# A change to a kernel

A Trainium2 kernel in raw Bass. Each change is traced through the code before it is run; then its result is given, and at the end why.

## The inputs

From the reference program:

~~~python
kernel_name = 'mk_conv_preact_d1_conv_nchw128_108dbe'
_drawn_inputs = setup_inputs
def setup_inputs(seed: int = 0):
    np.random.seed(seed)
    _w = jnp.asarray
    def _rec_inputs():
        import jax
        import jax.numpy as jnp
        _gk = jax.random.key(seed)
        x = -7.109e-05 + 0.9999 * jax.random.normal(jax.random.fold_in(_gk, 1), (8, 128, 256, 256), jnp.float32)
        return x
    x = _rec_inputs()
    def _L0_conv_setup():
        import jax, jax.numpy as jnp
        import numpy as np
        EPS = 1e-06
        key = jax.random.key(seed)
        kx, kw, kb = jax.random.split(key, 3)
        C = 128
        x = jax.random.normal(kx, (8, C, 256, 256), dtype=jnp.float32)
        W = jax.random.normal(kw, (C, C), dtype=jnp.float32) * (1.0 / np.sqrt(C))
        b = jax.random.normal(kb, (C,), dtype=jnp.float32) * 0.01
        return {'x': x, 'W': W, 'b': b}
    _L0_conv_all = _L0_conv_setup()
    _L0_conv_in = {k: v for k, v in _L0_conv_all.items() if k in ('W', 'b', )}
    del _L0_conv_all
    return {
        "x": x,
        "L0_conv_W": _L0_conv_in["W"],
        "L0_conv_b": _L0_conv_in["b"],
    }
def setup_inputs(seed=0):
    import zlib
    import numpy as np
    out = dict(_drawn_inputs(seed))
    spreads = {}
    factors = {'L0_conv_b': 8.0}
    for name, (base, spread) in spreads.items():
        noise = np.random.default_rng([zlib.crc32(name.encode()), seed]).standard_normal(out[name].shape)
        drawn = base * np.exp(spread * noise) if base else spread * noise
        out[name] = jnp.asarray(drawn.astype(out[name].dtype))
    for name, factor in factors.items():
        out[name] = (out[name] * factor).astype(out[name].dtype)
    return out
~~~

## The kernel

This version passes the check below. Lines that stand in the diff are not repeated here, as marked.

~~~python
import numpy as np
import concourse.bass as bass
from concourse import mybir
from contextlib import ExitStack
F32 = mybir.dt.float32
BF16 = mybir.dt.bfloat16
ALU = mybir.AluOpType
ACT = mybir.ActivationFunctionType
AXIS_X = mybir.AxisListType.X
P = 128
GROUPS = 32
GN_EPS = 1e-5
NORM_EPS = 1e-6
TINY = 1e-30
SLOT = 1024
CHUNK = 256
TILES = 4
SPLIT = 4
BANK = 512
COPIES = 32 // SPLIT
# ... lines 21 to 27 stand in the diff
LAG_OUT = 9
LAG_STORE = 10
# ... lines 30 to 36 stand in the diff
    piece = row % 32 // SPLIT
    parts = {
        "ident": np.eye(P),
        "group_avg": (row[:, None] // per == row[None] // per) / per,
# ... lines 41 to 46 stand in the diff
    for k in range(SPLIT):
# ... lines 48 to 53 stand in the diff
    sets = slots // SPLIT
# ... lines 55 to 71 stand in the diff
        def ps(name, shape):
            return ctx.enter_context(nc.psum_tensor(name, shape, F32))
        def sem(name):
            return ctx.enter_context(nc.semaphore(name))
        kept = sb("kept", [P, KEPT, SLOT])
        stream = sb("stream", [P, STREAM_RING, SLOT])
        stats_in = sb("stats_in", [P, STATS_RING, SLOT])
        squares = sb("squares", [P, 2, SLOT])
        scaled = sb("scaled", [P, 2, SLOT])
        unused = sb("unused", [P, 2, SLOT], BF16)
        const_sb = sb("const_sb", [P, sum(CONST_COLS.values())])
        pick_sb = sb("pick_sb", [P, SPLIT * TILES], BF16)
# ... lines 84 to 91 stand in the diff
        gate_shift = sb("gate_shift", [P, 1])
        out_shift = sb("out_shift", [P, 1])
        sum_sq = sb("sum_sq", [P, CHUNK])
        var = sb("var", [P, CHUNK])
        root = sb("root", [P, CHUNK])
        approx = sb("approx", [P, CHUNK])
        miss = sb("miss", [P, CHUNK])
        piece = sb("piece", [P, CHUNK], BF16)
        pieces = sb("pieces", [P, 2, CHUNK], BF16)
        factor = sum_sq
        sums_ps = ps("sums_ps", [P, 2, 2, CHUNK])
        small_ps = sums_ps[:, 0, 0, :]
        factor_ps = ps("factor_ps", [P, SLOT])
        proj_ps = ps("proj_ps", [P, 2, SLOT])
        at, col = {}, 0
        for name, n in CONST_COLS.items():
            at[name] = const_sb[:, col:col + n]
            col += n
        w_in = scaled[:, 0, 0:P]
        w_centred = scaled[:, 0, P:2 * P]
        pivot = bn[:, 0, 1:2]
        neg_mean, inv_std, mean, gate_new = (new_scalars[:, i:i + 1] for i in range(4))
        consts_loaded = sem("consts_loaded")
        kept_loaded = [sem(f"kept_loaded{i}") for i in range(KEPT)]
        kept_stored = [sem(f"kept_stored{i}") for i in range(KEPT)]
        stream_loaded = [sem(f"stream_loaded{i}") for i in range(STREAM_RING)]
        stream_stored = [sem(f"stream_stored{i}") for i in range(STREAM_RING)]
        stats_loaded = [sem(f"stats_loaded{i}") for i in range(STATS_RING)]
        w_sum_ready = sem("w_sum_ready")
        w_centred_ready = sem("w_centred_ready")
        w_turned = sem("w_turned")
        w_ready = sem("w_ready")
        bn_done = sem("bn_done")
        act_done = sem("act_done")
        gn_step = sem("gn_step")
        group_mean_done = sem("group_mean_done")
        group_var_done = sem("group_var_done")
        gn_root_done = sem("gn_root_done")
        norm_scalars_set = sem("norm_scalars_set")
        gate_shift_set = sem("gate_shift_set")
        out_shift_set = sem("out_shift_set")
        normed = sem("normed")
        squared = sem("squared")
        summed = sem("summed")
        factors_spread = sem("factors_spread")
        scaled_done = sem("scaled_done")
        projected = sem("projected")
        gated = sem("gated")
        finished = sem("finished")
        sum_sq_done = sem("sum_sq_done")
        var_sum_done = sem("var_sum_done")
        var_done = sem("var_done")
        root_done = sem("root_done")
        root_sq_done = sem("root_sq_done")
        root_eps_done = sem("root_eps_done")
        approx_done = sem("approx_done")
        miss_done = sem("miss_done")
        miss_scaled = sem("miss_scaled")
        miss_squared = sem("miss_squared")
        factor_done = sem("factor_done")
        piece_a_done = sem("piece_a_done")
# ... lines 153 to 158 stand in the diff
        def wait_apart(eng, semaphore, value):
            eng.wait_ge(semaphore, value)
            if not isinstance(value, int):
                eng.sem_inc(wait_passed, 1)
        def place(s):
            return kept[:, s, :] if s < KEPT else stream[:, (s - KEPT) % STREAM_RING, :]
        def steps(own, before, nxt):
            return range(slots if own or nxt else LAG_STORE)
        def behind(step, lag, own, before, nxt=False):
            s = step - lag
            return s % slots if (before if s < 0 else own if s < slots else nxt) else None
        def set_behind(step, lag, b, own, before):
            if (step - lag) % SPLIT or behind(step, lag, own, before) is None:
                return None
# ... lines 173 to 182 stand in the diff
                eng.wait_ge(stats_loaded[k], (n * stats_uses[k] + i // STATS_RING + 1) * 16)
                return stats_in[:, k, :]
            eng.wait_ge(kept_loaded[i - streamed], (n + 1) * 16)
            return kept[:, i - streamed, :]
        def over_periods(eng, period):
            period(-1, own=False, before=False, nxt=True)
            period(0, own=True, before=False, nxt=batches > 1)
            if batches > 2:
                with eng.Fori(1, batches - 1) as b:
                    period(b, own=True, before=True, nxt=True)
            if batches > 1:
                period(batches - 1, own=True, before=True, nxt=False)
            period(batches, own=False, before=True, nxt=False)
        block = ctx.enter_context(nc.Block())
        @block.sync
        def _(sp):
            sp.dma_start(const_sb[:, :], const).then_inc(consts_loaded, 16)
            sp.dma_start(pick_sb[:, :], pick).then_inc(consts_loaded, 16)
            sp.dma_start(w_in, w).then_inc(consts_loaded, 16)
            sp.dma_start(bias_sb[:, :], bias).then_inc(consts_loaded, 16)
            def columns(s):
                return slice(s * SLOT, (s + 1) * SLOT)
            def at_batch(array, b, s):
# ... lines 206 to 222 stand in the diff
                    if not first:
# ... lines 224 to 229 stand in the diff
                        wait_apart(sp, finished, b * slots + step - LAG_STORE + 1)
                        b_of = b if step >= LAG_STORE else b - 1
                        sp.dma_start(at_batch(out, b_of, s), place(s)).then_inc(done, 16)
                    s = step + LEAD
                    if own and KEPT <= s < slots:
                        k, turn = (s - KEPT) % STREAM_RING, (s - KEPT) // STREAM_RING
                        if before or turn:
                            wait_apart(sp, stream_stored[k], (b * uses[k] + turn) * 16)
# ... lines 238 to 245 stand in the diff
            for k in range(STREAM_RING):
                wait_apart(sp, stream_stored[k], batches * uses[k] * 16)
        @block.gpsimd
# ... lines 249 to 257 stand in the diff
                            wait_apart(pool, gn_step, (batch + 1) * GN_STEPS)
                            if own:
                                wait_apart(pool, normed, batch * slots)
                            nc.gpsimd.tensor_copy(norm_scalars[:, :], new_scalars[:, 0:2]).then_inc(norm_scalars_set, 1)
                            wait_apart(pool, norm_scalars_set, batch + 1)
                        if s >= KEPT:
                            k, turn = (s - KEPT) % STREAM_RING, (s - KEPT) // STREAM_RING
                            wait_apart(pool, stream_loaded[k], (batch * uses[k] + turn + 1) * 16)
                        nc.gpsimd.tensor_scalar(place(s), place(s), norm_scalars[:, 0:1], norm_scalars[:, 1:2],
                                                ALU.add, ALU.mult).then_inc(normed, 1)
# ... lines 268 to 273 stand in the diff
                                wait_apart(pool, finished, b * slots)
                            nc.gpsimd.tensor_copy(out_shift[:, :], mean).then_inc(out_shift_set, 1)
                            wait_apart(pool, out_shift_set, b + 1)
                        wait_apart(pool, gated, b * slots + step - LAG_OUT + 1)
                        nc.gpsimd.tensor_scalar(place(s), place(s), 1.0, out_shift[:, 0:1],
                                                ALU.mult, ALU.add).then_inc(finished, 1)
            over_periods(pool, period)
# ... lines 281 to 323 stand in the diff
            over_periods(act, period)
        @block.vector
        def _(dve):
            dve.wait_ge(consts_loaded, 64)
            nc.vector.reduce_sum(w_sum[:, :], w_in, AXIS_X).then_inc(w_sum_ready, 1)
            dve.wait_ge(w_sum_ready, 1)
            nc.vector.tensor_scalar(w_sum[:, :], w_sum[:, :], 1.0 / P, None, ALU.mult).then_inc(w_sum_ready, 1)
            dve.wait_ge(w_sum_ready, 2)
# ... lines 332 to 338 stand in the diff
                    instruction.then_inc(gn_step, 1)
                    dve.wait_ge(gn_step, n * GN_STEPS + done[0])
# ... lines 341 to 358 stand in the diff
                    then(nc.vector.tensor_scalar(cell(6), cell(4), pivot, None, ALU.add))
                elif part == 1:
                    dve.wait_ge(group_mean_done, n + 1)
                    then(nc.vector.tensor_scalar(cell(7), cell(6), small_ps[:, 0:1], None, ALU.subtract))
                    then(nc.vector.scalar_tensor_tensor(out=cell(7), in0=cell(7), scalar=cell(7), in1=cell(5),
                                                        op0=ALU.mult, op1=ALU.subtract))
                elif part == 2:
                    dve.wait_ge(group_var_done, n + 1)
                    then(nc.vector.tensor_scalar(cell(8), small_ps[:, 1:2], 0.0, GN_EPS, ALU.max, ALU.add))
                else:
                    dve.wait_ge(gn_root_done, n + 1)
                    then(nc.vector.reciprocal(cell(10), cell(9)))
                    then(nc.vector.scalar_tensor_tensor(out=cell(11), in0=cell(8), scalar=cell(10), in1=cell(9),
                                                        op0=ALU.mult, op1=ALU.add))
                    then(nc.vector.tensor_scalar(cell(11), cell(11), 0.5, None, ALU.mult))
                    if not isinstance(n, int) or n > 0:
                        dve.wait_ge(out_shift_set, n)
                    then(nc.vector.tensor_scalar(neg_mean, small_ps[:, 0:1], -1.0, None, ALU.mult))
                    then(nc.vector.tensor_copy(mean, small_ps[:, 0:1]))
                    then(nc.vector.tensor_scalar(gate_new, cell(11), bias_sb[:, 0:1], None, ALU.add))
# ... lines 379 to 384 stand in the diff
                            return
                        count = b * slots + step - LAG_FACTOR
                        dve.wait_ge(factors_spread, count + 1)
                        if before or s >= 2:
                            dve.wait_ge(projected, count - 1)
                        nc.vector.tensor_tensor(scaled[:, s % 2, :], place(s), factor_ps[:, :], ALU.mult)\
                            .then_inc(scaled_done, 1)
                    def gate():
                        if (s := behind(step, LAG_OUT, own, before)) is None:
                            return
                        if s == 0:
                            if before:
                                dve.wait_ge(gated, b * slots)
                            nc.vector.tensor_copy(gate_shift[:, :], gate_new).then_inc(gate_shift_set, 1)
                            dve.wait_ge(gate_shift_set, b + 1)
# ... lines 400 to 422 stand in the diff
                            .then_inc(var_sum_done, 1)
# ... lines 424 to 429 stand in the diff
                        nc.vector.scalar_tensor_tensor(out=miss[:, :], in0=miss[:, :], scalar=-0.5, in1=approx[:, :],
                                                       op0=ALU.mult, op1=ALU.mult).then_inc(miss_scaled, 1)
                    if (ready := set_behind(step, LAG_FIT, b, own, before)) is not None:
                        dve.wait_ge(factor_done, ready)
                        dve.wait_ge(piece_a_done, ready)
# ... lines 435 to 450 stand in the diff
            pe.wait_ge(consts_loaded, 64)
            pe.wait_ge(w_centred_ready, 1)
            nc.tensor.matmul(small_ps[:, 0:P], w_centred, at["ident"], start=True, stop=True).then_inc(w_turned, 1)
            pe.wait_ge(w_ready, 1)
            def spread(b, step, s):
                if s % SPLIT == 0:
                    pe.wait_ge(pieces_done, b * sets + (step - LAG_SPREAD) // SPLIT + 1)
                if step != LAG_SPREAD or not isinstance(b, int) or b > 0:
                    pe.wait_ge(scaled_done, b * slots + step - LAG_SPREAD)
                for t in range(TILES):
                    j = s % SPLIT * TILES + t
                    mm = nc.tensor.matmul(factor_ps[:, t * CHUNK:(t + 1) * CHUNK], pick_sb[:, j:j + 1].to_broadcast([P, P]),
                                          pieces[:, s // SPLIT % 2, :],
                                          start=True, stop=True)
                mm.then_inc(factors_spread, 1)
            def sums(b, s, before):
                pe.wait_ge(squared, b * slots + s + 1)
                if s % SPLIT == 0 and (before or s >= 2 * SPLIT):
                    pe.wait_ge(var_sum_done, b * sets + s // SPLIT - 1)
                k = s % SPLIT
                rows = at["sum_rows"][:, 32 * k:32 * k + 32]
                for which, data in enumerate((place(s), squares[:, s % 2, :])):
                    for t in range(TILES):
                        mm = nc.tensor.matmul(sums_of(s)[32 * t:32 * t + 32, which, :], rows,
                                              data[:, t * CHUNK:(t + 1) * CHUNK],
                                              start=(which == 0 and k == 0), stop=(which == 1 and k == SPLIT - 1),
                                              skip_group_check=True)
                mm.then_inc(summed, 1)
            def project(b, step, s):
                count = b * slots + step - LAG_FACTOR
                pe.wait_ge(scaled_done, count + 1)
                if step >= LAG_FACTOR + 2 or not isinstance(b, int) or b > 0:
                    pe.wait_ge(gated, count - 1)
                for h in range(0, SLOT, BANK):
                    mm = nc.tensor.matmul(proj_ps[:, s % 2, h:h + BANK], w_t[:, :], scaled[:, s % 2, h:h + BANK],
                                          start=True, stop=True)
                mm.then_inc(projected, 1)
            def period(b, own, before, nxt):
                for step in steps(own, before, nxt):
                    if (s := behind(step, LAG_SPREAD, own, before)) is not None:
                        spread(b, step, s)
                    if (s := behind(step, LAG_FACTOR, own, before)) is not None:
                        project(b, step, s)
                    if own:
                        sums(b, step, before)
                    if nxt and step == GN_STEP:
                        pe.wait_ge(gn_step, (b + 1) * GN_STEPS + 9)
                        nc.tensor.matmul(small_ps[:, 0:1], at["group_avg"], gn[:, 6:7], start=True, stop=True)\
                            .then_inc(group_mean_done, 1)
                    if nxt and step == GN_STEP + 1:
                        pe.wait_ge(gn_step, (b + 1) * GN_STEPS + 11)
                        nc.tensor.matmul(small_ps[:, 1:2], at["group_avg"], gn[:, 7:8], start=True, stop=True)\
                            .then_inc(group_var_done, 1)
            over_periods(pe, period)
def kernel(x, L0_conv_W, L0_conv_b):
    import concourse.bacc as bacc
    from concourse.bass_utils import run_bass_kernel_spmd
    batches, channels, height, width = x.shape
    const, pick = constants(channels)
    arrays = {
        "x": np.ascontiguousarray(x).reshape(batches, channels, height * width),
        "w": np.ascontiguousarray(L0_conv_W),
        "bias": np.ascontiguousarray(L0_conv_b).reshape(channels, 1),
        "const": const,
        "pick": pick,
    }
    nc = bacc.Bacc("TRN2", target_bir_lowering=False, num_devices=1)
    args = [nc.dram_tensor(k, a.shape, mybir.dt.from_np(a.dtype), kind="ExternalInput").ap() for k, a in arrays.items()]
    out = nc.dram_tensor("out", arrays["x"].shape, F32, kind="ExternalOutput").ap()
    norm_gate_kernel(nc, *args, out)
    result = run_bass_kernel_spmd(nc, [arrays], core_ids=[0])
    return result.results[0]["out"].reshape(x.shape)
~~~

## The check

Each version is built for the chip and then run in the instruction-level simulator with its race detector on. The run must end, and the outputs must be finite and agree with the reference within bounds. A version can fail by a data race, a semaphore race, a deadlock, NaN or inf, wrong values, a read of memory that it has not written, or a refusal by the build. The simulator fills memory that was never written with NaN and refuses most reads of bytes that still belong to an earlier tile. The race detector takes semaphore waits and drains, with what follows from them, as order. Queue order serves between TensorE's matmuls and transposes, except in the row-tile case below; on another engine it does not order a compute instruction's write after an earlier compute instruction's read, whatever the distance. It also counts as data races, when nothing orders them, two engines on one PSUM bank and 32-partition quadrant, reads included; two matmuls from different row tiles of one tiling mode into one bank and quadrant; and two Pool instructions in which different Q7 cores both read or both write the same 16 partitions, the cores being counted from each operand's start partition. A wait on an engine's compute instruction covers its earlier compute instructions. Most reads of SBUF or PSUM bytes last written under another tensor's name are refused, padding included.

## Change 1, to the kernel above

~~~diff
--- before.py
+++ after.py
@@ -21,7 +21,10 @@
 KEPT = 26
 STREAM_RING = 14
 STATS_RING = 4
-DVE_SHARE = 4
+STATS_ALL = [6] * 7 + [3] * 6 + [2] * 2
+STATS_DVE = [2, 1] * 3 + [2] + [0] * 8
+FIRST_ALL = [6, 6, 4] * 4
+FIRST_DVE = [4, 3, 3] * 4
 LAG_VAR, LAG_ROOT, LAG_FIT, LAG_PIECES = 4, 5, 6, 7
 LAG_SPREAD = 7
 LAG_FACTOR = 8
@@ -30,7 +33,7 @@
 NORM_LEAD = 1
 LEAD = 3
 STATS_LEAD = 2
-CONST_COLS = {"ident": P, "group_avg": P, "sum_rows": SPLIT * 32, "minus_bc": 1, "minus_c": 1}
+CONST_COLS = {"ident": P, "group_avg": P, "sum_rows": SPLIT * 32, "minus_bc": 1, "minus_c": 1, "norm_eps": 1}
 def constants(channels):
     per = channels // GROUPS
     row = np.arange(P)
@@ -41,6 +44,7 @@
         "sum_rows": np.tile(np.arange(32)[None] % SPLIT == np.arange(SPLIT)[:, None], (P, 1, 1)).reshape(P, -1),
         "minus_bc": -((piece == 1) | (piece == 2)).astype(np.float32)[:, None],
         "minus_c": -(piece == 2).astype(np.float32)[:, None],
+        "norm_eps": np.full((P, 1), NORM_EPS),
     }
     const = np.concatenate([parts[k].astype(np.float32) for k in CONST_COLS], axis=1)
     pick = np.zeros((P, SPLIT, TILES), np.float32)
@@ -48,6 +52,28 @@
         for t in range(TILES):
             pick[(row // 32 == t) & (row % SPLIT == k) & (piece < 3), k, t] = 1.0
     return const, pick.reshape(P, -1).astype(mybir.dt.np(BF16))
+def plan_statistics(takes, takes_dve):
+    begun = []
+    for k, (count, dve) in enumerate(zip(takes, takes_dve)):
+        passes = 2 * (count - dve)
+        steps = [k * SPLIT + p * SPLIT // passes for p in range(passes)]
+        for p in range(0, passes, 2):
+            begun.append((steps[p] + 0.5, "act", steps[p:p + 2]))
+        for d in range(dve):
+            step = k * SPLIT + (0 if k == 0 and d == 0 else SPLIT - 1 - d * SPLIT // dve)
+            begun.append((step, "dve", [step]))
+    begun.sort()
+    return Plan(begun)
+class Plan:
+    def __init__(self, begun):
+        self.engine = [engine for _, engine, _ in begun]
+        self.begin = [steps[0] for _, _, steps in begun]
+        self.steps = [steps for _, _, steps in begun]
+        self.index = [self.engine[:i].count(e) for i, e in enumerate(self.engine)]
+        self.bn_slots, self.act_slots = self.engine.count("dve"), self.engine.count("act")
+    def at(self, step, engine):
+        return [(i, p) for i, steps in enumerate(self.steps) if self.engine[i] == engine
+                for p, t in enumerate(steps) if t == step]
 def norm_gate_kernel(nc, x, w, bias, const, pick, out):
     batches, _, pixels = x.shape
     slots = pixels // SLOT
@@ -55,17 +81,16 @@
     streamed = slots - KEPT
     uses = [len(range(k, streamed, STREAM_RING)) for k in range(STREAM_RING)]
     stats_uses = [len(range(k, streamed, STATS_RING)) for k in range(STATS_RING)]
-    bn_slots = slots // DVE_SHARE
-    act_slots = slots - bn_slots
-    bn_pixels, act_pixels = bn_slots * SLOT, act_slots * SLOT
     assert slots * SLOT == pixels
-    early = 28
-    early_items = early * 3 // 2
-    late_steps = slots - early - 5
-    stats_step = [i * 2 // 3 if i < early_items else early + (i - early_items) * late_steps // (slots - early_items)
-                  for i in range(slots)]
-    def stats_items(step):
-        return [i for i in range(slots) if stats_step[i] == step]
+    plan = plan_statistics(STATS_ALL, STATS_DVE)
+    first_plan = plan_statistics(FIRST_ALL, FIRST_DVE)
+    assert len(plan.begin) == len(first_plan.begin) == slots
+    def bn_before(n):
+        return 0 if isinstance(n, int) and n == 0 else n * plan.bn_slots + (first_plan.bn_slots - plan.bn_slots)
+    def act_before(n):
+        if isinstance(n, int) and n == 0:
+            return 0
+        return n * (2 * plan.act_slots) + 2 * (first_plan.act_slots - plan.act_slots)
     with ExitStack() as ctx:
         def sb(name, shape, dt=F32):
             return ctx.enter_context(nc.sbuf_tensor(name, shape, dt))
@@ -84,8 +109,8 @@
         w_t = sb("w_t", [P, P])
         bias_sb = sb("bias_sb", [P, 1])
         w_sum = sb("w_sum", [P, 1])
-        bn = sb("bn", [P, 2 * bn_slots, 6])
-        act_sums = sb("act_sums", [P, 2, act_slots])
+        bn = sb("bn", [P, 2 * max(plan.bn_slots, first_plan.bn_slots), 6])
+        act_sums = sb("act_sums", [P, 2, max(plan.act_slots, first_plan.act_slots)])
         gn = sb("gn", [P, 16])
         new_scalars = sb("new_scalars", [P, 4])
         norm_scalars = sb("norm_scalars", [P, 2])
@@ -153,6 +178,7 @@
         rest_done = sem("rest_done")
         piece_b_done = sem("piece_b_done")
         pieces_done = sem("pieces_done")
+        SUM_SQ_AFTER = 2
         wait_passed = sem("wait_passed")
         GN_STEPS = 19
         GN_STEP = slots - 4
@@ -173,10 +199,6 @@
             return b * sets + (step - lag) // SPLIT + 1
         def sums_of(s):
             return sums_ps[:, s // SPLIT % 2, :, :]
-        def is_bn(i):
-            return i % DVE_SHARE == 0
-        def act_index(i):
-            return i - i // DVE_SHARE - 1
         def wait_stats_data(eng, n, i):
             if i < streamed:
                 k = i % STATS_RING
@@ -206,17 +228,17 @@
                 if isinstance(b, int):
                     return array[b, :, columns(s)]
                 return array[bass.ds(b, 1), :, columns(s)].rearrange("a c n -> (a c) n")
-            def load_stats(n, i, first):
+            def load_stats(n, i, of, first):
                 if i < streamed:
                     k = i % STATS_RING
                     last = i - STATS_RING
-                    if last >= 0 and is_bn(last):
-                        wait_apart(sp, bn_done, n * bn_slots + last // DVE_SHARE + 1)
+                    if last >= 0 and of.engine[last] == "dve":
+                        wait_apart(sp, bn_done, bn_before(n) + (of.index[last] + 1))
                     elif last >= 0:
-                        wait_apart(sp, act_done, 2 * (n * act_slots + act_index(last) + 1))
+                        wait_apart(sp, act_done, act_before(n) + 2 * (of.index[last] + 1))
                     elif not first:
-                        wait_apart(sp, bn_done, n * bn_slots)
-                        wait_apart(sp, act_done, 2 * n * act_slots)
+                        wait_apart(sp, bn_done, bn_before(n))
+                        wait_apart(sp, act_done, act_before(n))
                     sp.dma_start(stats_in[:, k, :], at_batch(x, n, KEPT + i)).then_inc(stats_loaded[k], 16)
                 else:
                     s = i - streamed
@@ -224,6 +246,7 @@
                         wait_apart(sp, kept_stored[s], n * 16)
                     sp.dma_start(kept[:, s, :], at_batch(x, n, s)).then_inc(kept_loaded[s], 16)
             def period(b, own, before, nxt):
+                of = plan if own else first_plan
                 for step in steps(own, before, nxt):
                     if (s := behind(step, LAG_STORE, own, before)) is not None:
                         done = kept_stored[s] if s < KEPT else stream_stored[(s - KEPT) % STREAM_RING]
@@ -238,8 +261,9 @@
                         sp.dma_start(stream[:, k, :], at_batch(x, b, s)).then_inc(stream_loaded[k], 16)
                     if nxt:
                         for ahead in range(STATS_LEAD + 1) if step == 0 else [STATS_LEAD]:
-                            for i in stats_items(step + ahead):
-                                load_stats(b + 1, i, not own)
+                            for i, begin in enumerate(of.begin):
+                                if begin == step + ahead:
+                                    load_stats(b + 1, i, of, first=not own)
             over_periods(sp, period)
             for k in range(KEPT):
                 wait_apart(sp, kept_stored[k], batches * 16)
@@ -249,9 +273,6 @@
         def _(pool):
             def period(b, own, before, nxt):
                 for step in steps(own, before, nxt):
-                    if (fit := set_behind(step, LAG_FIT, b, own, before)) is not None:
-                        wait_apart(pool, miss_scaled, fit)
-                        nc.gpsimd.tensor_tensor(miss[:, :], miss[:, :], approx[:, :], ALU.mult).then_inc(miss_squared, 1)
                     if (s := behind(step, -NORM_LEAD, own, before, nxt)) is not None:
                         batch = b if step + NORM_LEAD < slots else b + 1
                         if s == 0:
@@ -268,6 +289,8 @@
                     if (of_root := set_behind(step, LAG_ROOT, b, own, before)) is not None:
                         wait_apart(pool, root_sq_done, of_root)
                         nc.gpsimd.tensor_tensor(miss[:, :], var[:, :], miss[:, :], ALU.subtract).then_inc(miss_done, 1)
+                        wait_apart(pool, miss_scaled, of_root)
+                        nc.gpsimd.tensor_tensor(miss[:, :], miss[:, :], approx[:, :], ALU.mult).then_inc(miss_squared, 1)
                     if (s := behind(step, LAG_OUT, own, before)) is not None:
                         if s == 0:
                             if before:
@@ -281,43 +304,47 @@
         @block.scalar
         def _(act):
             act.wait_ge(consts_loaded, 64)
-            def stats(n, i):
-                data = wait_stats_data(act, n, i)
-                a = act_index(i)
-                if i == 1:
-                    act.wait_ge(bn_done, n * bn_slots + 1)
-                for which, function in enumerate((ACT.Identity, ACT.Square)):
-                    before = 2 * (n * act_slots + a) + which
-                    if not isinstance(n, int) or before >= 2:
-                        act.wait_ge(act_done, before - 1)
-                    nc.scalar.activation(unused[:, which, :], data, function, bias=pivot, scale=-1.0,
-                                         accum_out=act_sums[:, which, a:a + 1]).then_inc(act_done, 1)
+            def statistics(n, step, of, count):
+                for i, which in todo[:count]:
+                    data = wait_stats_data(act, n, i)
+                    a = of.index[i]
+                    if a == 0 and which == 0:
+                        act.wait_ge(bn_done, bn_before(n) + 1)
+                    done = 2 * a + which
+                    if not isinstance(n, int) or n > 0 or done >= 2:
+                        act.wait_ge(act_done, act_before(n) + (done - 1))
+                    nc.scalar.activation(unused[:, which, :], data, (ACT.Identity, ACT.Square)[which], bias=pivot,
+                                         scale=-1.0, accum_out=act_sums[:, which, a:a + 1]).then_inc(act_done, 1)
+                del todo[:count]
+            todo = []
             def period(b, own, before, nxt):
+                of = plan if own else first_plan
                 for step in steps(own, before, nxt):
-                    if (done := set_behind(step, LAG_ROOT, b, own, before)) is not None:
-                        act.wait_ge(var_done, done)
-                        nc.scalar.activation(root[:, :], var[:, :], ACT.Sqrt).then_inc(root_done, 1)
-                    if (pieces_of := set_behind(step, LAG_PIECES, b, own, before)) is not None:
-                        act.wait_ge(rest_done, pieces_of)
+                    if nxt:
+                        todo.extend(of.at(step, "act"))
+                    if (done := set_behind(step, LAG_PIECES, b, own, before)) is not None:
+                        act.wait_ge(rest_done, done)
                         nc.scalar.copy(piece[:, :], factor[:, :]).then_inc(piece_b_done, 1)
                     if own:
                         act.wait_ge(normed, b * slots + step + 1)
                         if before or step >= 2:
                             act.wait_ge(summed, b * slots + step - 1)
                         nc.scalar.activation(squares[:, step % 2, :], place(step), ACT.Square).then_inc(squared, 1)
-                    if done is not None:
+                    if (done := set_behind(step, LAG_ROOT, b, own, before)) is not None:
+                        act.wait_ge(var_done, done)
+                        nc.scalar.activation(root[:, :], var[:, :], ACT.Sqrt).then_inc(root_done, 1)
                         act.wait_ge(root_done, done)
+                        nc.scalar.add(approx[:, :], root[:, :], at["norm_eps"]).then_inc(root_eps_done, 1)
                         nc.scalar.activation(miss[:, :], root[:, :], ACT.Square).then_inc(root_sq_done, 1)
-                    if (fit := set_behind(step, LAG_FIT, b, own, before)) is not None:
-                        act.wait_ge(factor_done, fit)
+                    if (done := set_behind(step, LAG_FIT, b, own, before)) is not None:
+                        statistics(b + 1, step, of, 1)
+                        act.wait_ge(factor_done, done)
                         nc.scalar.copy(piece[:, :], factor[:, :]).then_inc(piece_a_done, 1)
-                    if (of_var := set_behind(step, LAG_VAR, b, own, before)) is not None:
+                    if (done := set_behind(step, LAG_VAR, b, own, before)) is not None:
+                        statistics(b + 1, step, of, SUM_SQ_AFTER)
                         act.wait_ge(summed, b * slots + step)
                         nc.scalar.activation(sum_sq[:, :], sums_of(step - LAG_VAR)[:, 0, :], ACT.Square).then_inc(sum_sq_done, 1)
-                    if nxt:
-                        for i in stats_items(step):
-                            if not is_bn(i):
-                                stats(b + 1, i)
+                    statistics(b + 1, step, of, len(todo))
                     if nxt and step == GN_STEP + 2:
                         act.wait_ge(gn_step, (b + 1) * GN_STEPS + 12)
                         nc.scalar.activation(gn[:, 9:10], gn[:, 8:9], ACT.Sqrt).then_inc(gn_root_done, 1)
@@ -332,7 +359,7 @@
             nc.vector.tensor_scalar(w_centred, w_in, w_sum[:, 0:1], None, ALU.subtract).then_inc(w_centred_ready, 1)
             dve.wait_ge(w_turned, 1)
             nc.vector.tensor_copy(w_t[:, :], small_ps[:, 0:P]).then_inc(w_ready, 1)
-            def gn_scalars(n, part):
+            def gn_scalars(n, part, of):
                 done = [(0, 9, 11, 12)[part]]
                 def then(instruction):
                     done[0] += 1
@@ -341,18 +368,19 @@
                 def cell(i, m=1):
                     return gn[:, i:i + m]
                 if part == 0:
-                    total = bn_pixels + act_pixels
-                    wait_apart(dve, bn_done, (n + 1) * bn_slots)
-                    then(nc.vector.bn_aggr(cell(0, 2), bn[:, :, :].rearrange("p a b -> p (a b)")))
-                    dve.wait_ge(act_done, (n + 1) * 2 * act_slots)
-                    then(nc.vector.reduce_sum(cell(2, 2), act_sums[:, :, :], AXIS_X))
+                    total = slots * SLOT
+                    bn_part = of.bn_slots / slots
+                    wait_apart(dve, bn_done, bn_before(n) + of.bn_slots)
+                    then(nc.vector.bn_aggr(cell(0, 2), bn[:, 0:2 * of.bn_slots, :].rearrange("p a b -> p (a b)")))
+                    dve.wait_ge(act_done, act_before(n) + 2 * of.act_slots)
+                    then(nc.vector.reduce_sum(cell(2, 2), act_sums[:, :, 0:of.act_slots], AXIS_X))
                     then(nc.vector.tensor_scalar(cell(2, 2), cell(2, 2), 1.0 / total, None, ALU.mult))
                     then(nc.vector.tensor_scalar(cell(4), cell(0), pivot, None, ALU.subtract))
                     then(nc.vector.scalar_tensor_tensor(out=cell(5), in0=cell(4), scalar=cell(4), in1=cell(1),
                                                         op0=ALU.mult, op1=ALU.add))
-                    then(nc.vector.scalar_tensor_tensor(out=cell(4), in0=cell(4), scalar=bn_pixels / total, in1=cell(2),
+                    then(nc.vector.scalar_tensor_tensor(out=cell(4), in0=cell(4), scalar=bn_part, in1=cell(2),
                                                         op0=ALU.mult, op1=ALU.subtract))
-                    then(nc.vector.scalar_tensor_tensor(out=cell(5), in0=cell(5), scalar=bn_pixels / total, in1=cell(3),
+                    then(nc.vector.scalar_tensor_tensor(out=cell(5), in0=cell(5), scalar=bn_part, in1=cell(3),
                                                         op0=ALU.mult, op1=ALU.add))
                     then(nc.vector.scalar_tensor_tensor(out=cell(5), in0=cell(4), scalar=cell(4), in1=cell(5),
                                                         op0=ALU.mult, op1=ALU.subtract))
@@ -379,6 +407,7 @@
                     then(nc.vector.reciprocal(inv_std, cell(11)))
                     assert done[0] == GN_STEPS
             def period(b, own, before, nxt):
+                of = plan if own else first_plan
                 for step in steps(own, before, nxt):
                     def scale():
                         if (s := behind(step, LAG_FACTOR, own, before)) is None:
@@ -400,23 +429,7 @@
                         dve.wait_ge(projected, b * slots + step - LAG_OUT + 1)
                         nc.vector.scalar_tensor_tensor(out=place(s), in0=proj_ps[:, s % 2, :], scalar=gate_shift[:, 0:1],
                                                        in1=place(s), op0=ALU.add, op1=ALU.mult).then_inc(gated, 1)
-                    if (ready := set_behind(step, LAG_PIECES, b, own, before)) is not None:
-                        dve.wait_ge(rest_done, ready)
-                        dve.wait_ge(piece_b_done, ready)
-                        nc.vector.scalar_tensor_tensor(out=pieces[:, (step - LAG_PIECES) // SPLIT % 2, :], in0=piece[:, :], scalar=at["minus_c"],
-                                                       in1=factor[:, :], op0=ALU.mult, op1=ALU.add).then_inc(pieces_done, 1)
-                    scale()
-                    if (ready := set_behind(step, LAG_ROOT, b, own, before)) is not None:
-                        dve.wait_ge(root_done, ready)
-                        nc.vector.tensor_scalar(approx[:, :], root[:, :], NORM_EPS, None, ALU.add).then_inc(root_eps_done, 1)
-                        dve.wait_ge(root_eps_done, ready)
-                        nc.vector.reciprocal(approx[:, :], approx[:, :]).then_inc(approx_done, 1)
-                    if (ready := set_behind(step, LAG_FIT, b, own, before)) is not None:
-                        dve.wait_ge(miss_squared, ready)
-                        nc.vector.scalar_tensor_tensor(out=factor[:, :], in0=miss[:, :], scalar=1.0, in1=approx[:, :],
-                                                       op0=ALU.add, op1=ALU.mult).then_inc(factor_done, 1)
-                    gate()
-                    if (ready := set_behind(step, LAG_VAR, b, own, before)) is not None:
+                    def var_of_sums(ready):
                         dve.wait_ge(sum_sq_done, ready)
                         nc.vector.scalar_tensor_tensor(out=var[:, :], in0=sum_sq[:, :], scalar=-1.0 / P,
                                                        in1=sums_of(step - LAG_VAR)[:, 1, :], op0=ALU.mult, op1=ALU.add)\
@@ -424,6 +437,23 @@
                         dve.wait_ge(var_sum_done, ready)
                         nc.vector.tensor_scalar(var[:, :], var[:, :], TINY, 1.0 / (P - 1), ALU.max, ALU.mult)\
                             .then_inc(var_done, 1)
+                    scale()
+                    if (ready := set_behind(step, LAG_ROOT, b, own, before)) is not None:
+                        dve.wait_ge(root_eps_done, ready)
+                        nc.vector.reciprocal(approx[:, :], approx[:, :]).then_inc(approx_done, 1)
+                    if (ready := set_behind(step, LAG_FIT, b, own, before)) is not None:
+                        dve.wait_ge(miss_squared, ready)
+                        nc.vector.scalar_tensor_tensor(out=factor[:, :], in0=miss[:, :], scalar=1.0, in1=approx[:, :],
+                                                       op0=ALU.add, op1=ALU.mult).then_inc(factor_done, 1)
+                    if (ready := set_behind(step, LAG_PIECES, b, own, before)) is not None:
+                        dve.wait_ge(rest_done, ready)
+                        dve.wait_ge(piece_b_done, ready)
+                        nc.vector.scalar_tensor_tensor(out=pieces[:, (step - LAG_PIECES) // SPLIT % 2, :], in0=piece[:, :],
+                                                       scalar=at["minus_c"], in1=factor[:, :],
+                                                       op0=ALU.mult, op1=ALU.add).then_inc(pieces_done, 1)
+                    gate()
+                    if (ready := set_behind(step, LAG_VAR, b, own, before)) is not None:
+                        var_of_sums(ready)
                     if (ready := set_behind(step, LAG_ROOT, b, own, before)) is not None:
                         dve.wait_ge(approx_done, ready)
                         dve.wait_ge(miss_done, ready)
@@ -435,16 +465,15 @@
                         nc.vector.scalar_tensor_tensor(out=factor[:, :], in0=piece[:, :], scalar=at["minus_bc"],
                                                        in1=factor[:, :], op0=ALU.mult, op1=ALU.add).then_inc(rest_done, 1)
                     if nxt:
-                        for i in stats_items(step):
-                            if is_bn(i):
-                                data = wait_stats_data(dve, b + 1, i)
-                                j = 2 * (i // DVE_SHARE)
-                                nc.vector.bn_stats(bn[:, j, :], data[:, 0:BANK])
-                                nc.vector.bn_stats(bn[:, j + 1, :], data[:, BANK:SLOT]).then_inc(bn_done, 1)
+                        for i, _ in of.at(step, "dve"):
+                            data = wait_stats_data(dve, b + 1, i)
+                            j = 2 * of.index[i]
+                            nc.vector.bn_stats(bn[:, j, :], data[:, 0:BANK])
+                            nc.vector.bn_stats(bn[:, j + 1, :], data[:, BANK:SLOT]).then_inc(bn_done, 1)
                     if nxt and GN_STEP <= step <= GN_STEP + 2:
-                        gn_scalars(b + 1, step - GN_STEP)
+                        gn_scalars(b + 1, step - GN_STEP, of)
                     if nxt and step == GN_STEP + 2:
-                        gn_scalars(b + 1, 3)
+                        gn_scalars(b + 1, 3, of)
             over_periods(dve, period)
         @block.tensor
         def _(pe):
~~~

### Trace

1. Hunks in order.
- `DVE_SHARE` becomes four lists.
- `CONST_COLS` and `constants` gain column `norm_eps`.
- `plan_statistics` and `Plan` are added.
- `bn_before` and `act_before` replace the products for `bn_done` and `act_done`.
- `bn` and `act_sums` are resized.
- `SUM_SQ_AFTER = 2` is added; `is_bn` and `act_index` go.
- SP: `load_stats` takes a plan and gates the `stats_in` ring by it.
- Pool: the `miss_squared` product moves from the FIT step to the ROOT step.
- ACT: `statistics` draws on `todo` and is called before the FIT copy, before the `sum_sq` Square, and at step end. ACT also takes over writing `approx = root + eps`.
- DVE: `gn_scalars` takes the plan. The pieces block moves after `scale()`, the add of eps goes, and `bn_stats` follows the plan.

2. Plan sizes. `slots` = 65536/1024 = 64 and `streamed` = 38. `STATS_ALL` sums to 42 + 18 + 4 = 64 with DVE 11 and ACT 53. `FIRST_ALL` sums to 64 with DVE 40 and ACT 24. The assert holds. `bn_before(1)` = 11 + 29 = 40 and `bn_before(2)` = 51. `act_before(1)` = 106 - 58 = 48 = 2*24. The counts agree with the increments.

3. Plan contents. For `STATS_ALL[0]`=6 with DVE 2: passes = 8, steps 0,0,1,1,2,2,3,3, and DVE at steps 0 and 1. Sorted: item 0 is dve [0], item 1 act [0,0], item 2 dve [1], item 3 act [1,1], items 4 and 5 act. For 5 ACT items, passes fall at 4,4,4,5,5,6,6,6,7,7, so pairs may straddle steps, but `at` yields (i, p) in rising order. So `2 * a + which` counts up by one per pass, as `act_done` needs. The last group, k = 14, has passes at 56 to 59, before `GN_STEP` = 60.

4. Space. In bytes per partition: kept 106496, stream 57344, stats_in 16384, squares 8192, scaled 8192, unused 4096, const (384+3)*4 = 1548, pick 32, w_t 512, bn 80*24 = 1920, act_sums 424, the five CHUNK fp32 tensors 5120, piece and pieces 1536, small ones 104. The total is 211900. The Trainium skill's SBUF page gives about 208 KiB usable. It fits with about 1,000 bytes left, enough for a few rounded starts.

5. SP ring. In period -1, step 0 loads the items with begin 0, 1 and 2. The first group has dve at 0,0,1,2 and act [0,1],[2,3], hence six items. Item 4 waits on item 0 (`bn_done` 1) and item 5 on item 1 (`bn_done` 2). Both are DVE step 0 work on items already loaded, so the ring moves. For kept slots, item 38 begins around step 25 and is loaded at about 23, while slot 0's store is issued at step 10. `kept_stored` gates it.

6. Does moving the Pool product race on `miss` or `approx`? Pool writes `miss` and signals `miss_done`. DVE waits for `miss_done` and `approx_done`, scales, and increments `miss_scaled`. Pool waits `miss_scaled` and multiplies. DVE waits `miss_squared` at FIT and signals `factor_done`. ACT waits `factor_done` before its next `approx` or `miss` write four steps later. The chain is closed.

7. ACT's `nc.scalar.add(approx, root, at["norm_eps"])` comes after `root_done`, and ACT waited `consts_loaded` for 64. The ScalarE page allows a `[128,1]` pointer bias; whether this builder method takes one is not printed. DVE's reciprocal waits `root_eps_done`. The next Sqrt write of `root` follows the `factor_done` wait, which descends from `root_sq_done`, later than the add on ACT. Closed by that wait.

8. The pieces block after `scale()`: at step 7+4m, `scale` handles slot 4m-1, whose `factors_spread` comes from PE step 6+4m. PE then needs `pieces_done` for slot 4m. DVE supplies it after `scale` without needing that spread. No cycle here.

9. Does `statistics` ahead of the `sum_sq` Square delay something that it itself depends on? First period 0: `before` is False and step 0 gives s = -4, so `set_behind` is None. ACT drains `todo` at step end, waiting `bn_done` for `bn_before(1) + 1` = 41. DVE has no var work at step 0 and reaches `bn_stats`. Period 0 starts freely.

10. Now period b = 1, inside `Fori(1, 7)` with own, before and nxt all True (batches = 8). ACT step 0: `todo.extend(of.at(0, "act"))` gives (1,0) and (1,1). PIECES (0-7), ROOT (0-5) and FIT (0-6) are not multiples of 4, so those blocks are skipped. The Square of slot 0 is issued. Then LAG_VAR: (0-4) % 4 = 0, and `behind` gives slot 60, so the block is entered. Its first line is `statistics(b + 1, step, of, SUM_SQ_AFTER)`. For (1,0), `a` = 0 and `which` = 0, hence `act.wait_ge(bn_done, bn_before(n) + 1)` with n = 2: the value is 52.

11. Who raises `bn_done` to 52? Period -1 gives 40 and period 0 gives 11, together 51. The 52nd is item 0 of n = 2, issued by DVE in period 1, step 0, under `if nxt: for i, _ in of.at(step, "dve")`, near the end of the step.

12. What does DVE do before it? Step 0 has `if (ready := set_behind(step, LAG_VAR, ...))`: `var_of_sums(ready)`, with ready = 16 + (-4)//4 + 1 = 16. It opens with `dve.wait_ge(sum_sq_done, 16)`. Period 0 raised `sum_sq_done` at steps 4, 8, ..., 60, which is 15 times. The 16th is ACT's Square into `sum_sq` in period 1, step 0, placed after the `statistics` call of step 10.

13. Could another path break it? Only DVE's `bn_stats` increments `bn_done`, and only that ACT instruction increments `sum_sq_done`. Each engine runs its stream in order, so neither can reach the later line. ACT waits for DVE's 52nd and DVE waits for ACT's 16th. The old code issued the `sum_sq` Square before its statistics, so the cycle is new. DVE's earlier step 0 work (`scale`, `gate`) does not help, since the wait follows it anyway.

14. Weighing. The sizes, counts, rings and `miss`/`approx` chain close. The cycle of steps 10 to 13 depends on no timing and is met at the start of the second batch's period. Before it, in periods -1 and 0, no race was found. The forecast is a stop on mutual waits, with ACT at `bn_done` >= 52 and DVE at `sum_sq_done` >= 16.

Verdict before the run: it deadlocks (chance of passing: 3 in 100).

### Result

The version deadlocked.

~~~text
DeadlockException: Deadlock detected!
simulate(): machine quiescent with 15 timeline(s) still parked — deadlock:
  Core 0: ACT waits for DVE, DVE waits for ACT.
  The program has branches, so an instruction said to be still to come may never run.
  Core 0: ACT is stuck at I-11939 (FusedRegOps, just before kernel.py:316): bn_done (Sem189) is 51 and must be >= 52. DVE I-6444 (BNStats, kernel.py:472) would add 1, but comes 4 instructions after I-6431, where DVE is stuck; 10 more instructions would add to it.
  Core 0: DVE is stuck at I-6431 (TensorScalarPtr, kernel.py:434): sum_sq_done (Sem206) is 15 and must be >= 16. ACT I-4122 (Activation, kernel.py:346) would add 1, but comes 4 instructions after I-11939, where ACT is stuck; 32 more instructions would add to it.
  Core 0: SP is stuck at I-527 (EventSemaphore, just
~~~

## Trying a fix

Steps 10 to 12 found this fault: ACT waits for `bn_done` 52 (at 51) inside `statistics`, DVE for `sum_sq_done` 16 (at 15) in `var_of_sums`. The Square into `sum_sq` has to precede `statistics` at step 0, where pass `a` = 0 awaits that step's `bn_stats`.

~~~diff
--- before.py
+++ after.py
@@ -342,5 +342,5 @@
                         nc.scalar.copy(piece[:, :], factor[:, :]).then_inc(piece_a_done, 1)
                     if (done := set_behind(step, LAG_VAR, b, own, before)) is not None:
-                        statistics(b + 1, step, of, SUM_SQ_AFTER)
+                        statistics(b + 1, step, of, SUM_SQ_AFTER if step else 0)
                         act.wait_ge(summed, b * slots + step)
                         nc.scalar.activation(sum_sq[:, :], sums_of(step - LAG_VAR)[:, 0, :], ACT.Square).then_inc(sum_sq_done, 1)
~~~

At step 0 ACT now issues the `sum_sq` Square first, so DVE reaches `bn_stats` and raises `bn_done` to 52; the passes then run at step end. Only the pass with `a` = 0 has that wait, and it falls at step 0. Counts and space stay. The early call at step 2 takes item 4, whose ring slot is freed by DVE's step 0. The remaining risk is a race hidden in the loop or the later batches. Chance of passing: 85 in 100.

The patched version passed the check.

The pass confirms that the cycle at step 0 is gone and that no later period hid another fault the check can see; the patched version was not run on a chip. The patch cures the fault by order alone and adds no wait. It gives up a part of the change: at step 0 the two ACT passes no longer go ahead of the `sum_sq` Square. The early calls at later steps and in the FIT block stay.

## Why change 1 failed

The rule that decides comes from the code: each engine stops at its own wait and reaches later instructions only afterwards, so a wait placed ahead of a signal must not need anything that follows the other engine's wait for that signal. In the earlier kernel ACT issued the Square before its statistics, so its wait on `bn_done` closed no cycle. A chip would hang too: the Trainium skill's page on debugging hangs lists unsatisfiable semaphore waits as a cause.

The trace in hindsight. Steps 10 to 13 decided it, and they hold. The recount agrees elsewhere: 11 and 53 items in one plan, 40 and 24 in the other, and 211900 bytes per partition. Two doubts are settled by the build reaching the simulator: the about 1,000 bytes left in step 4, and in step 7 whether `nc.scalar.add` takes the column `at["norm_eps"]`. The closures of the `miss`/`approx` chain and of the pieces block in steps 6 and 8 fit the pass of the patched version, which leaves those lines as they were.

To carry over. When work is moved ahead of an instruction that another engine awaits, check whether any wait inside the moved work needs something that engine issues only after its own wait. Try the first step of a steady period, where the previous batch's tail meets the next batch's first item.
